# First full kernel: cross-attention plus MX-quantised gated FFN, hand-synchronised across five engines as one software-pipelined step loop

A Trainium2 kernel in raw Bass, reviewed for correctness before it was run.

## The reference

~~~python
import numpy as np
import jax
import jax.numpy as jnp
def _softmax(x, axis=-1):
    return jax.nn.softmax(x, axis=axis)
def _gelu(x):
    return jax.nn.gelu(x, approximate=True)
def _silu(x):
    return jax.nn.silu(x)
def _sigmoid(x):
    return jax.nn.sigmoid(x)
def _layernorm(x, axis=-1, eps=1e-05):
    m = jnp.mean(x, axis=axis, keepdims=True)
    v = jnp.var(x, axis=axis, keepdims=True)
    return (x - m) / jnp.sqrt(v + eps)
def _scatter_add(tgt, idx, src, axis=0):
    return tgt.at[idx].add(src)
def _segment_sum(src, seg, n):
    return jax.ops.segment_sum(src, seg, n)
kernel_name = 'mk_xattn_ffn_d1_seqx_r4_3600db'
def setup_inputs(seed: int=0):
    np.random.seed(seed)
    _w = jnp.asarray
    def _rec_inputs():
        import jax
        import jax.numpy as jnp
        _rk = jax.random.key(seed)
        x = 7.22e-05 + 1 * jax.random.normal(jax.random.fold_in(_rk, 1), (8, 256, 512), jnp.float32)
        _lenS = 256 - jax.random.randint(jax.random.fold_in(_rk, 7), (8,), 0, max(1, 256 // 4) + 1, jnp.int32)
        _lenS2 = 256 - jax.random.randint(jax.random.fold_in(_rk, 8), (8,), 0, max(1, 256 // 4) + 1, jnp.int32)
        _ctx_512P = jax.random.normal(jax.random.fold_in(_rk, 11), (8, 16, 128), jnp.float32)
        _ctx_512c = jax.random.dirichlet(jax.random.fold_in(_rk, 511), 0.3 * jnp.ones((16,), jnp.float32), (8, 256))
        _ctx_512t = jnp.einsum('bsk,bkd->bsd', _ctx_512c, _ctx_512P)
        _ctx_512t = _ctx_512t * jax.lax.rsqrt(jnp.mean(jnp.square(_ctx_512t)) + 1e-12) * 0.953939
        ctx_512 = -0.000514642 + 1.00011 * (_ctx_512t + 0.3 * jax.random.normal(jax.random.fold_in(_rk, 611), (8, 256, 128), jnp.float32))
        return (x, ctx_512)
    x, ctx_512 = _rec_inputs()
    def _L0_xattn_setup():
        import jax, jax.numpy as jnp
        import numpy as np
        import math
        NUM_Q_HEADS = 32
        NUM_KV_HEADS = 8
        key = jax.random.key(seed)
        k1, k2, k3 = jax.random.split(key, 3)
        B, S, E = (2, 512, 512)
        kv_E = NUM_KV_HEADS * (E // NUM_Q_HEADS)
        q = jax.random.normal(k1, (B, S, E), dtype=jnp.float32)
        k = jax.random.normal(k2, (B, S, kv_E), dtype=jnp.float32)
        v = jax.random.normal(k3, (B, S, kv_E), dtype=jnp.float32)
        return {'q': q, 'k': k, 'v': v}
    _L0_xattn_all = _L0_xattn_setup()
    _L0_xattn_in = {k: v for k, v in _L0_xattn_all.items() if k in ()}
    del _L0_xattn_all
    def _L0_ffn_setup():
        import jax, jax.numpy as jnp
        import numpy as np
        BLOCK = 32
        SCALE_EMAX = 127.0
        def _quantize_elem(x, ebits, mfrac, max_norm):
            ax = jnp.abs(x)
            priv = jnp.floor(jnp.log2(jnp.where(ax == 0, 1.0, ax)))
            min_exp = float(-2 ** (ebits - 1) + 2)
            priv = jnp.maximum(priv, min_exp)
            scale = jnp.exp2(priv - mfrac)
            q = jnp.round(x / scale) * scale
            return jnp.clip(q, -max_norm, max_norm)
        def _quantize_mx(x, ebits, mfrac, emax_elem, max_norm):
            shp = x.shape
            xb = x.reshape(shp[:-1] + (shp[-1] // BLOCK, BLOCK))
            amax = jnp.max(jnp.abs(xb), axis=-1, keepdims=True)
            sexp = jnp.floor(jnp.log2(jnp.where(amax == 0, 1.0, amax))) - emax_elem
            sexp = jnp.clip(sexp, -SCALE_EMAX, SCALE_EMAX)
            scale = jnp.exp2(sexp)
            q = _quantize_elem(xb / scale, ebits, mfrac, max_norm) * scale
            return q.reshape(shp)
        def _q_act(x):
            return _quantize_mx(x, 2, 3.0, 2.0, 7.5)
        def _q_w(w):
            return _quantize_mx(w, 2, 1.0, 2.0, 6.0)
        def _mx_linear(x, w):
            return jnp.einsum('bsh,oh->bso', _q_act(x), _q_w(w))
        key = jax.random.key(seed)
        k1, k2, k3, k4 = jax.random.split(key, 4)
        B, S, H, I = (1, 1024, 512, 2048)
        x = jax.random.normal(k1, (B, S, H), dtype=jnp.float32)
        w_gate = jax.random.normal(k2, (I, H), dtype=jnp.float32) * 0.02
        w_up = jax.random.normal(k3, (I, H), dtype=jnp.float32) * 0.02
        w_down = jax.random.normal(k4, (H, I), dtype=jnp.float32) * 0.02
        return {'x': x, 'w_gate': w_gate, 'w_up': w_up, 'w_down': w_down}
    _L0_ffn_all = _L0_ffn_setup()
    _L0_ffn_in = {k: v for k, v in _L0_ffn_all.items() if k in ('w_gate', 'w_up', 'w_down')}
    del _L0_ffn_all
    return {'x': x, 'ctx_512': ctx_512, 'L0_ffn_w_gate': _L0_ffn_in['w_gate'], 'L0_ffn_w_up': _L0_ffn_in['w_up'], 'L0_ffn_w_down': _L0_ffn_in['w_down']}
def reference(x, ctx_512, L0_ffn_w_gate, L0_ffn_w_up, L0_ffn_w_down):
    import jax
    import jax.numpy as jnp
    def _L0_xattn_ref(q, k, v):
        import jax, jax.numpy as jnp
        import numpy as np
        import math
        NUM_Q_HEADS = 32
        NUM_KV_HEADS = 8
        B, S, E = q.shape
        H, KV = (NUM_Q_HEADS, NUM_KV_HEADS)
        D = E // H
        G = H // KV
        scale = math.sqrt(D)
        qh = q.reshape(B, S, KV, G, D).transpose(0, 2, 3, 1, 4)
        kh = k.reshape(B, S, KV, D).transpose(0, 2, 1, 3)
        vh = v.reshape(B, S, KV, D).transpose(0, 2, 1, 3)
        scores = jnp.einsum('bkgsd,bktd->bkgst', qh, kh) / scale
        weights = jax.nn.softmax(scores, axis=-1)
        out = jnp.einsum('bkgst,bktd->bkgsd', weights, vh)
        return out.transpose(0, 3, 1, 2, 4).reshape(B, S, E)
    def _L0_ffn_ref(x, w_gate, w_up, w_down):
        import jax, jax.numpy as jnp
        import numpy as np
        BLOCK = 32
        SCALE_EMAX = 127.0
        def _quantize_elem(x, ebits, mfrac, max_norm):
            ax = jnp.abs(x)
            priv = jnp.floor(jnp.log2(jnp.where(ax == 0, 1.0, ax)))
            min_exp = float(-2 ** (ebits - 1) + 2)
            priv = jnp.maximum(priv, min_exp)
            scale = jnp.exp2(priv - mfrac)
            q = jnp.round(x / scale) * scale
            return jnp.clip(q, -max_norm, max_norm)
        def _quantize_mx(x, ebits, mfrac, emax_elem, max_norm):
            shp = x.shape
            xb = x.reshape(shp[:-1] + (shp[-1] // BLOCK, BLOCK))
            amax = jnp.max(jnp.abs(xb), axis=-1, keepdims=True)
            sexp = jnp.floor(jnp.log2(jnp.where(amax == 0, 1.0, amax))) - emax_elem
            sexp = jnp.clip(sexp, -SCALE_EMAX, SCALE_EMAX)
            scale = jnp.exp2(sexp)
            q = _quantize_elem(xb / scale, ebits, mfrac, max_norm) * scale
            return q.reshape(shp)
        def _q_act(x):
            return _quantize_mx(x, 2, 3.0, 2.0, 7.5)
        def _q_w(w):
            return _quantize_mx(w, 2, 1.0, 2.0, 6.0)
        def _mx_linear(x, w):
            return jnp.einsum('bsh,oh->bso', _q_act(x), _q_w(w))
        gate = _mx_linear(x, w_gate)
        up = _mx_linear(x, w_up)
        inter = jax.nn.silu(gate) * up
        return _mx_linear(inter, w_down)
    x = x + _L0_xattn_ref(_layernorm(x, axis=-1), ctx_512, ctx_512)
    x = x + _L0_ffn_ref(_layernorm(x, axis=-1), L0_ffn_w_gate, L0_ffn_w_up, L0_ffn_w_down)
    return x
_drawn_inputs = setup_inputs
def setup_inputs(seed=0):
    import zlib
    import numpy as np
    out = dict(_drawn_inputs(seed))
    spreads = {}
    factors = {}
    for name, (base, spread) in spreads.items():
        noise = np.random.default_rng([zlib.crc32(name.encode()), seed]).standard_normal(out[name].shape)
        drawn = base * np.exp(spread * noise) if base else spread * noise
        out[name] = jnp.asarray(drawn.astype(out[name].dtype))
    for name, factor in factors.items():
        out[name] = (out[name] * factor).astype(out[name].dtype)
    return out
~~~

## The kernel

A first version; none has passed the check yet.

The kernel computes layernorm, grouped cross-attention and a block-quantised SwiGLU FFN, with residuals, for eight batches on one core. Weights are quantised and transposed once into SBUF. A loop of skewed steps then overlaps q/k preparation, row maxima, exponentials, PV, the second layernorm and the FFN. Near-fp32 scores come from three-term bf16 splits of q, k and the negated row maximum, contracted over 99 rows. Activation rounding uses fp8e4 with the block scale chosen so that fp8's subnormal step equals the reference's smallest step.

~~~python
from contextlib import ExitStack
import numpy as np
import concourse.bass as bass
from concourse import mybir
F32, BF16, F8, U32 = mybir.dt.float32, mybir.dt.bfloat16, mybir.dt.float8e4, mybir.dt.uint32
ALU, ACT, AX = mybir.AluOpType, mybir.ActivationFunctionType, mybir.AxisListType
P = 128
B, S, E = 8, 256, 512
NC = S // P
CTX = 128
D = 16
H, KV = E // D, CTX // D
G = H // KV
I = 2048
EC, IC = E // P, I // P
IB = 512
NB = I // IB
Q_TERMS, K_TERMS = (0, 0, 0, 1, 1, 2), (0, 1, 2, 0, 1, 0)
KROWS = D * len(Q_TERMS)
MROWS = KROWS + 3
QW = E + CTX
BLK = 32
EPS = 1e-5
EXPONENT = 0x7F800000
TINY = 2.0 ** -100
LAG_EXP = 10
LAG_PV = LAG_EXP + 1
LAG_OT = LAG_EXP + 5
LAG_LN2 = LAG_EXP + 10
LAG_HT = LAG_LN2 + 2
LAG_FFN = LAG_LN2 + 3
LAG_DOWN = LAG_FFN + 2
STEPS = B * KV
def build(nc, x, ctx, w_gate, w_up, w_down, out):
    stack = ExitStack()
    with stack:
        def sb(name, shape, dt):
            return stack.enter_context(nc.sbuf_tensor(name, shape, dt))
        def ps(name, shape, dt=F32):
            return stack.enter_context(nc.psum_tensor(name, shape, dt))
        def sem(name):
            return stack.enter_context(nc.semaphore(name))
        wT = sb("wT", [P, 3, EC * I], BF16)
        xr = sb("xr", [P, B, NC, E], F32)
        arena = sb("arena", [P, 18432], F32)
        va = sb("va", [P, 4, NC, KV, 32], F32)
        qc = sb("qc", [P, NC, QW], F32)
        qres = sb("qres", [P, NC, QW], F32)
        qs = sb("qs", [P, 3, NC, QW], BF16)
        qTs = sb("qTs", [P, 3, QW // P, S], BF16)
        ident = sb("ident", [P, P], BF16)
        identf = sb("identf", [P, P], F32)
        neghalf = sb("neghalf", [P, NC], F32)
        stats = sb("stats", [P, NC, 6], F32)
        meanvar = sb("meanvar", [P, NC, 2], F32)
        veps = sb("veps", [P, NC], F32)
        rstd = sb("rstd", [P, NC], F32)
        nm = sb("nm", [P, 2, NC, H], F32)
        nres = sb("nres", [P, NC, H], F32)
        ns = sb("ns", [P, NC, 3, H], BF16)
        mT = sb("mT", [3 * H, S], BF16)
        rden = sb("rden", [P, 16], F32)
        att = sb("att", [P, 16, D], F32)
        stats2 = sb("stats2", [P, 6], F32)
        meanvar2 = sb("meanvar2", [P, 2], F32)
        veps2 = sb("veps2", [P, 1], F32)
        rstd2 = sb("rstd2", [P, 1], F32)
        y = sb("y", [P, E], F32)
        NBK = E // BLK
        ya_max, ya_exp, ya_scale, ya_inv = (sb(n, [P, NBK], F32) for n in ("ya_max", "ya_exp", "ya_scale", "ya_inv"))
        y8 = sb("y8", [P, E], F8)
        y8c = sb("y8c", [P, E], F8)
        yq = sb("yq", [P, E], BF16)
        hT = sb("hT", [P, 2, EC, P], BF16)
        th = sb("th", [P, IB], F32)
        upc = sb("upc", [P, IB], F32)
        gth = sb("gth", [P, IB], F32)
        u = sb("u", [P, IB], F32)
        u_max, u_exp, u_scale, u_inv = (sb(n, [P, IB // BLK], F32) for n in ("u_max", "u_exp", "u_scale", "u_inv"))
        u8 = sb("u8", [P, IB], F8)
        u8c = sb("u8c", [P, IB], F8)
        uq = sb("uq", [P, IB], BF16)
        uT = sb("uT", [P, 2, IB // P, P], BF16)
        def part(first, words, dt):
            v = arena[:, first:first + words]
            return v if dt == F32 else v.bitcast(dt)
        qT = [part(4096 * i, 4096, BF16).rearrange("p (h s) -> p h s", h=H) for i in range(2)]
        kT = [part(8192 + 1024 * i, 1024, BF16).rearrange("p (h s) -> p h s", h=KV) for i in range(4)]
        pt = [part(12288 + 2048 * i, 2048, F32).rearrange("p (t n) -> p t n", t=NC) for i in range(2)]
        oT = part(16384, 2048, F32).rearrange("p (g s) -> p g s", g=KV)
        CH = 2048
        wnat = [part(2048 * i, CH, F32) for i in range(2)]
        wy = [part(4096 + 2048 * i, CH, F32) for i in range(2)]
        wmag = part(8192, CH, F32)
        wsum = part(10240, CH, F32)
        wq = [part(12288 + 1024 * i, CH // 2, BF16) for i in range(2)]
        wqc = [part(14336 + 1024 * i, CH // 2, BF16) for i in range(2)]
        wqs = wq
        WB = CH // BLK
        wscale = [part(16384 + WB * i, WB, F32) for i in range(2)]
        winv = [part(16384 + 2 * WB + WB * i, WB, F32) for i in range(2)]
        wmax = part(16384 + 4 * WB, WB, F32)
        wexp = part(16384 + 5 * WB, WB, F32)
        smax = ps("smax", [P, 2, S])
        sexp = [ps(f"sexp{i}", [P, 2 * S]) for i in range(2)]
        gate_ps = ps("gate_ps", [P, IB])
        up_ps = ps("up_ps", [P, IB])
        down_ps = ps("down_ps", [P, E])
        abank = ps("abank", [P, 512])
        fbank = ps("fbank", [P, 512])
        abank_bf = abank[:, :].bitcast(BF16)
        fbank_bf = fbank[:, :].bitcast(BF16)
        wbank = [gate_ps[:, :].bitcast(BF16), up_ps[:, :].bitcast(BF16)]
        q_scratch = nc.dram_tensor("q_scratch", [B, 3, QW, S], BF16).ap()
        m_scratch = nc.dram_tensor("m_scratch", [B, 3, H * S], BF16).ap()
        x_loaded = [sem(f"x_loaded{b}") for b in range(B)]
        names = """ctx_loaded id_zero id_one idf_one va_zero va_one k_ones half_set
            w_max w_exp w_scaled w_inv w_norm w_mag w_bits w_sum w_rounded w_clipped w_scaledback w_transposed
            w_placed
            ln_stats ln_aggr ln_veps ln_rstd ln_done q_one q_res q_two q_three va_set q_transposed q_placed
            q_stored qT_low qT_high
            smax_ready max_done n_one n_res n_two n_three m_transposed m_placed m_stored m_loaded
            sexp_ready exp_done pv_done o_placed o_transposed den_done att_done x1_done
            l2_stats l2_aggr l2_veps l2_rstd l2_done ya_maxed ya_exped ya_scaled ya_inved y8_done y8c_done
            yq_done h_transposed h_placed
            gate_ready up_ready th_done upc_done gth_done u_done u_maxed u_exped u_scaled u_inved u8_done
            u8c_done uq_done u_transposed u_placed down_done out_done out_stored""".split()
        sm = {n: sem(n) for n in names}
        w_loaded = [sem(f"w_loaded{i}") for i in range(2)]
        def W(eng, name, n):
            if n > 0:
                eng.wait_ge(sm[name], n)
        weights = (w_gate, w_up, w_down)
        NCHUNK = 12
        def chunk_source(n):
            w, k = weights[n // 4], n % 4
            if n < 8:
                return w[k * 512:(k + 1) * 512, :].rearrange("(r p) h -> p r h", p=P)
            return w[k * P:(k + 1) * P, :].rearrange("p (r h) -> p r h", r=4)
        def stages(s, lag, every=1):
            k = s - lag
            return k if 0 <= k < STEPS else None
        PRE = 8
        LAST = STEPS + LAG_DOWN + 1
        block = stack.enter_context(nc.Block())
        @block.sync
        def _(sp):
            sp.dma_start(xr[:, 0], x[0].rearrange("(c p) e -> p c e", p=P)).then_inc(x_loaded[0], 16)
            for n in range(NCHUNK):
                if n >= 2:
                    W(sp, "w_norm", n - 1)
                    W(sp, "w_max", n - 1)
                sp.dma_start(wnat[n % 2].rearrange("p (r h) -> p r h", r=4), chunk_source(n)).then_inc(w_loaded[n % 2], 16)
                if 1 <= n < B:
                    sp.dma_start(xr[:, n], x[n].rearrange("(c p) e -> p c e", p=P)).then_inc(x_loaded[n], 16)
            for s in range(-PRE, LAST):
                b, k = (s + PRE) // KV, (s + PRE) % KV
                if b < B:
                    if k == 0:
                        W(sp, "q_res", b)
                        W(sp, "va_set", b)
                        W(sp, "q_one", b)
                        sp.dma_start(qc[:, :, E:QW], ctx[b].rearrange("(c p) e -> p c e", p=P)).then_inc(sm["ctx_loaded"], 16)
                    if k == 5:
                        W(sp, "q_placed", 6 * (b + 1))
                        sp.dma_start(q_scratch[b].rearrange("t (c r) s -> r (t c) s", r=P),
                                     qTs[:, :, :, :].rearrange("r t c s -> r (t c) s")).then_inc(sm["q_stored"], 16)
                        W(sp, "w_placed", 2 * NCHUNK)
                        W(sp, "w_scaledback", NCHUNK)
                        W(sp, "q_stored", 16 * (b + 1))
                        W(sp, "qT_low", 192 * b)
                        W(sp, "qT_high", 96 * b)
                        W(sp, "exp_done", 4 * (KV * (b - 2) + 4))
                        W(sp, "max_done", 4 * (KV * (b - 2) + 4))
                        for t in range(6):
                            rows = slice(D * t, D * t + D)
                            qsrc = q_scratch[b, Q_TERMS[t], 0:E, :].rearrange("(h d) s -> d h s", d=D)
                            ksrc = q_scratch[b, K_TERMS[t], E:QW, :].rearrange("(h d) s -> d h s", d=D)
                            sp.dma_start(qT[b % 2][rows, 0:16, :], qsrc[:, 0:16, :]).then_inc(sm["qT_low"], 16)
                            sp.dma_start(kT[b % 4][rows, :, :], ksrc).then_inc(sm["qT_low"], 16)
                if (s - 1) % KV == 0 and s > 1 or s == -1:
                    b2 = max(s - 1, 0) // KV
                    if b2 < B:
                        W(sp, "exp_done", 4 * KV * (b2 - 1))
                        for t in range(6):
                            rows = slice(D * t, D * t + D)
                            qsrc = q_scratch[b2, Q_TERMS[t], 0:E, :].rearrange("(h d) s -> d h s", d=D)
                            sp.dma_start(qT[b2 % 2][rows, 16:32, :], qsrc[:, 16:32, :]).then_inc(sm["qT_high"], 16)
                g = stages(s, KV)
                if g is not None and g % KV == 0:
                    b = g // KV
                    W(sp, "m_placed", b + 1)
                    sp.dma_start(m_scratch[b].rearrange("t (h s) -> (t h) s", s=S), mT[:, :]).then_inc(sm["m_stored"], 16)
                    W(sp, "m_stored", 16 * (b + 1))
                    sp.dma_start(qT[b % 2][KROWS:MROWS, :, :].rearrange("t h s -> t (h s)"), m_scratch[b]).then_inc(sm["m_loaded"], 16)
                v = stages(s, LAG_DOWN + 1)
                if v is not None and v % NB == NB - 1:
                    t = v // NB
                    W(sp, "out_done", t + 1)
                    sp.dma_start(out[t // NC, (t % NC) * P:(t % NC + 1) * P, :], xr[:, t // NC, t % NC]).then_inc(sm["out_stored"], 16)
            W(sp, "out_stored", 16 * B * NC)
        @block.gpsimd
        def _(pool):
            gp = nc.gpsimd
            gp.memset(ident[:, :], 0.0).then_inc(sm["id_zero"], 1)
            gp.memset(identf[:, :], 0.0).then_inc(sm["id_zero"], 1)
            W(pool, "id_zero", 2)
            for m, name in ((ident, "id_one"), (identf, "idf_one")):
                gp.affine_select(out=m[:, :], in_=m[:, :], compare_op=ALU.not_equal, fill=1.0, base=0,
                                 pattern=[[-1, P]], channel_multiplier=1).then_inc(sm[name], 1)
            gp.memset(neghalf[:, :], -0.5).then_inc(sm["half_set"], 1)
            gp.memset(va[:, :, :, :, :], 0.0).then_inc(sm["va_zero"], 1)
            W(pool, "va_zero", 1)
            gp.memset(va[:, :, :, :, D:D + 1], 1.0).then_inc(sm["va_one"], 1)
            W(pool, "va_one", 1)
            def bcast(t, n):
                return t.rearrange("p (n o) -> p n o", o=1).broadcast_to([P, n, BLK])
            for n in range(NCHUNK + 1):
                if n < NCHUNK:
                    pool.wait_ge(w_loaded[n % 2], 16 * (n // 2 + 1))
                    W(pool, "w_inv", n + 1)
                    W(pool, "w_rounded", n - 1)
                    gp.tensor_tensor(wy[n % 2].rearrange("p (n o) -> p n o", o=BLK),
                                     wnat[n % 2].rearrange("p (n o) -> p n o", o=BLK),
                                     bcast(winv[n % 2], WB), ALU.mult).then_inc(sm["w_norm"], 1)
                if n >= 1:
                    m = n - 1
                    W(pool, "w_clipped", m + 1)
                    gp.tensor_tensor(wqs[m % 2].rearrange("p (n o) -> p n o", o=BLK),
                                     wqc[m % 2].rearrange("p (n o) -> p n o", o=BLK),
                                     bcast(wscale[m % 2], WB), ALU.mult).then_inc(sm["w_scaledback"], 1)
            for s in range(-PRE, LAST):
                b, k = (s + PRE) // KV, (s + PRE) % KV
                v = stages(s, LAG_FFN + 1)
                if v is not None:
                    W(pool, "u_inved", v + 1)
                    W(pool, "u8c_done", v)
                    gp.tensor_tensor(u8[:, :].rearrange("p (n o) -> p n o", o=BLK), u[:, :].rearrange("p (n o) -> p n o", o=BLK),
                                     bcast(u_inv[:, :], IB // BLK), ALU.mult, saturate=False).then_inc(sm["u8_done"], 1)
                v = stages(s, LAG_FFN)
                if v is not None:
                    W(pool, "gth_done", v + 1)
                    W(pool, "upc_done", v + 1)
                    W(pool, "u8_done", v)
                    gp.tensor_tensor(u[:, :], gth[:, :], upc[:, :], ALU.mult).then_inc(sm["u_done"], 1)
                v = stages(s, LAG_FFN + 1)
                if v is not None:
                    W(pool, "u8c_done", v + 1)
                    W(pool, "u_transposed", v)
                    gp.tensor_tensor(uq[:, :].rearrange("p (n o) -> p n o", o=BLK), u8c[:, :].rearrange("p (n o) -> p n o", o=BLK),
                                     bcast(u_scale[:, :], IB // BLK), ALU.mult).then_inc(sm["uq_done"], 1)
                if b < B:
                    if k == 0:
                        W(pool, "half_set", 1)
                        W(pool, "ln_aggr", 2 * (b + 1))
                        gp.tensor_scalar(veps[:, :], meanvar[:, :, 1], EPS, None, ALU.add).then_inc(sm["ln_veps"], 1)
                        W(pool, "ln_veps", b + 1)
                        W(pool, "ln_done", 2 * b)
                        gp.tensor_tensor(rstd[:, :], veps[:, :], neghalf[:, :], ALU.pow).then_inc(sm["ln_rstd"], 1)
                    if k == 2:
                        W(pool, "q_one", b + 1)
                        W(pool, "q_two", b)
                        W(pool, "q_three", b)
                        gp.tensor_tensor(qres[:, :, :], qc[:, :, :], qs[:, 0], ALU.subtract).then_inc(sm["q_res"], 1)
                        W(pool, "pv_done", KV * (b - 3))
                        gp.tensor_copy(va[:, b % 4, :, :, 0:D], qc[:, :, E:QW].rearrange("p c (h d) -> p c h d", d=D)).then_inc(sm["va_set"], 1)
                    if k == 3:
                        W(pool, "q_two", b + 1)
                        W(pool, "q_transposed", 6 * b)
                        gp.tensor_tensor(qs[:, 2], qres[:, :, :], qs[:, 1], ALU.subtract).then_inc(sm["q_three"], 1)
                g = stages(s, KV)
                if g is not None and g % KV == 0:
                    b = g // KV
                    W(pool, "max_done", 4 * KV * (b + 1))
                    W(pool, "m_transposed", b)
                    gp.tensor_copy(ns[:, :, 0, :], nm[:, b % 2]).then_inc(sm["n_one"], 1)
                    W(pool, "n_one", b + 1)
                    gp.tensor_tensor(nres[:, :, :], nm[:, b % 2], ns[:, :, 0, :], ALU.subtract).then_inc(sm["n_res"], 1)
                    W(pool, "n_res", b + 1)
                    gp.tensor_copy(ns[:, :, 1, :], nres[:, :, :]).then_inc(sm["n_two"], 1)
                    W(pool, "n_two", b + 1)
                    gp.tensor_tensor(ns[:, :, 2, :], nres[:, :, :], ns[:, :, 1, :], ALU.subtract).then_inc(sm["n_three"], 1)
                o = stages(s, LAG_OT)
                if o is not None and o % 4 == 0:
                    b, hf = o // KV, o % KV // 4
                    for c in range(NC):
                        i = 4 * b + 2 * hf + c
                        W(pool, "att_done", i + 1)
                        gp.tensor_tensor(xr[:, b, c, hf * 256:hf * 256 + 256], xr[:, b, c, hf * 256:hf * 256 + 256],
                                         att[:, :, :].rearrange("p h d -> p (h d)"), ALU.add).then_inc(sm["x1_done"], 1)
                l = stages(s, LAG_LN2)
                if l is not None and l % 4 == 0:
                    t = l // 4
                    W(pool, "l2_aggr", t + 1)
                    gp.tensor_scalar(veps2[:, :], meanvar2[:, 1:2], EPS, None, ALU.add).then_inc(sm["l2_veps"], 1)
                    W(pool, "l2_veps", t + 1)
                    W(pool, "l2_done", t)
                    gp.tensor_tensor(rstd2[:, :], veps2[:, :], neghalf[:, 0:1], ALU.pow).then_inc(sm["l2_rstd"], 1)
                    W(pool, "ya_inved", t + 1)
                    W(pool, "y8c_done", t)
                    gp.tensor_tensor(y8[:, :].rearrange("p (n o) -> p n o", o=BLK), y[:, :].rearrange("p (n o) -> p n o", o=BLK),
                                     bcast(ya_inv[:, :], NBK), ALU.mult, saturate=False).then_inc(sm["y8_done"], 1)
                l = stages(s, LAG_LN2 + 1)
                if l is not None and l % 4 == 0:
                    t = l // 4
                    W(pool, "y8c_done", t + 1)
                    W(pool, "h_transposed", t)
                    gp.tensor_tensor(yq[:, :].rearrange("p (n o) -> p n o", o=BLK), y8c[:, :].rearrange("p (n o) -> p n o", o=BLK),
                                     bcast(ya_scale[:, :], NBK), ALU.mult).then_inc(sm["yq_done"], 1)
        @block.scalar
        def _(act):
            sc = nc.scalar
            wg = wT[:, :, :].rearrange("p w (c i) -> p w c i", c=EC)
            wd = wT[:, 2, :].rearrange("p (c o) -> p c o", c=IC)
            for n in range(NCHUNK):
                w, k = n // 4, n % 4
                for h in range(2):
                    W(act, "w_transposed", 2 * n + h + 1)
                    if w < 2:
                        sc.activation(wg[:, w, :, k * 512 + h * 256:k * 512 + h * 256 + 256].rearrange("p c (r i) -> p r c i", r=2),
                                      wbank[h].rearrange("p (r c i) -> p r c i", r=2, c=EC), ACT.Copy).then_inc(sm["w_placed"], 1)
                    else:
                        sc.activation(wd[:, 8 * h:8 * h + 8, k * P:k * P + P],
                                      wbank[h].rearrange("p (c i) -> p c i", c=8), ACT.Copy).then_inc(sm["w_placed"], 1)
            def exps(s, n):
                g = stages(s, LAG_EXP)
                if g is None:
                    return
                if n == 0:
                    W(act, "pv_done", g - 1)
                tc, hp = n // 2, n % 2
                W(act, "sexp_ready", 4 * g + n + 1)
                sc.activation(pt[g % 2][:, tc, hp * 512:hp * 512 + 512], sexp[n % 2][:, :], ACT.Exp,
                              scale=float(D) ** -0.5).then_inc(sm["exp_done"], 1)
            for s in range(-PRE, LAST):
                b, k = (s + PRE) // KV, (s + PRE) % KV
                exps(s, 0)
                v = stages(s, LAG_DOWN)
                if v is not None:
                    W(act, "u_transposed", v + 1)
                    W(act, "down_done", v - 1)
                    sc.activation(uT[:, v % 2].rearrange("p c i -> p (c i)"), fbank_bf[:, 0:IB], ACT.Copy).then_inc(sm["u_placed"], 1)
                exps(s, 1)
                v = stages(s, LAG_FFN)
                if v is not None:
                    W(act, "gate_ready", v + 1)
                    W(act, "gth_done", v)
                    sc.activation(th[:, :], gate_ps[:, :], ACT.Tanh, scale=0.5).then_inc(sm["th_done"], 1)
                exps(s, 2)
                if v is not None:
                    W(act, "up_ready", v + 1)
                    W(act, "u_done", v)
                    sc.activation(upc[:, :], up_ps[:, :], ACT.Copy, scale=0.5).then_inc(sm["upc_done"], 1)
                exps(s, 3)
                g = stages(s, LAG_PV)
                if g is not None:
                    W(act, "pv_done", g + 1)
                    W(act, "o_transposed", 4 * (g // KV - 1) + 2 * (g % KV // 4) + 2)
                    sc.activation(oT[:, g % KV, :], abank[:, 0:S], ACT.Copy).then_inc(sm["o_placed"], 1)
                if b < B:
                    if k == 1:
                        W(act, "ln_done", 2 * (b + 1))
                        W(act, "ctx_loaded", 16 * (b + 1))
                        W(act, "q_transposed", 6 * b)
                        sc.activation(qs[:, 0], qc[:, :, :], ACT.Copy).then_inc(sm["q_one"], 1)
                    if k == 2:
                        W(act, "q_res", b + 1)
                        sc.activation(qs[:, 1], qres[:, :, :], ACT.Copy).then_inc(sm["q_two"], 1)
                    if k in (3, 4):
                        for j in ((0, 1, 2), (3, 4, 5))[k - 3]:
                            p3, c = j // 2, j % 2
                            W(act, "q_transposed", 6 * b + j + 1)
                            if j == 0:
                                W(act, "q_stored", 16 * b)
                            sc.activation(qTs[:, p3, :, c * P:c * P + P], abank_bf[:, 0:QW].rearrange("p (c s) -> p c s", s=P),
                                          ACT.Copy).then_inc(sm["q_placed"], 1)
                g = stages(s, KV)
                if g is not None and g % KV == 0:
                    b = g // KV
                    W(act, "m_transposed", b + 1)
                    W(act, "m_stored", 16 * b)
                    sc.activation(mT[:, :], abank_bf[0:3 * H, 0:S], ACT.Copy).then_inc(sm["m_placed"], 1)
                h = stages(s, LAG_HT)
                if h is not None and h % 4 == 0:
                    t = h // 4
                    W(act, "h_transposed", t + 1)
                    W(act, "up_ready", NB * (t - 1))
                    sc.activation(hT[:, t % 2].rearrange("p c i -> p (c i)"), fbank_bf[:, 0:E], ACT.Copy).then_inc(sm["h_placed"], 1)
        @block.vector
        def _(dve):
            ve = nc.vector
            def block_max(out_, in_):
                return ve.tensor_reduce(out_, in_.rearrange("p (n o) -> p n o", o=BLK), AX.X, ALU.max,
                                        apply_absolute_value=True)
            def exponent(out_, in_):
                return ve.tensor_scalar(out_.bitcast(U32), in_.bitcast(U32), EXPONENT, None, ALU.bitwise_and)
            def weight_scale(n):
                dve.wait_ge(w_loaded[n % 2], 16 * (n // 2 + 1))
                block_max(wmax, wnat[n % 2]).then_inc(sm["w_max"], 1)
                W(dve, "w_max", n + 1)
                exponent(wexp, wmax).then_inc(sm["w_exp"], 1)
                W(dve, "w_exp", n + 1)
                W(dve, "w_scaledback", n - 1)
                ve.tensor_scalar(wscale[n % 2], wexp, TINY, 0.25, ALU.max, ALU.mult).then_inc(sm["w_scaled"], 1)
                W(dve, "w_scaled", n + 1)
                W(dve, "w_norm", n - 1)
                ve.reciprocal(winv[n % 2], wscale[n % 2]).then_inc(sm["w_inv"], 1)
            weight_scale(0)
            for n in range(NCHUNK):
                if n + 1 < NCHUNK:
                    weight_scale(n + 1)
                W(dve, "w_norm", n + 1)
                exponent(wmag, wy[n % 2]).then_inc(sm["w_bits"], 1)
                W(dve, "w_bits", n + 1)
                ve.tensor_scalar(wmag, wmag, 1.0, 1.5 * 2.0 ** 22, ALU.max, ALU.mult).then_inc(sm["w_mag"], 1)
                W(dve, "w_mag", n + 1)
                ve.tensor_tensor(wsum, wy[n % 2], wmag, ALU.add).then_inc(sm["w_sum"], 1)
                W(dve, "w_sum", n + 1)
                W(dve, "w_transposed", 2 * (n - 1))
                ve.tensor_tensor(wq[n % 2], wsum, wmag, ALU.subtract).then_inc(sm["w_rounded"], 1)
                W(dve, "w_rounded", n + 1)
                ve.tensor_scalar(wqc[n % 2], wq[n % 2], 6.0, -6.0, ALU.min, ALU.max).then_inc(sm["w_clipped"], 1)
            W(dve, "w_scaledback", NCHUNK)
            for i in range(4):
                ve.memset(kT[i][KROWS:MROWS, :, :], 1.0).then_inc(sm["k_ones"], 1)
            def row_max(s, n):
                g = stages(s, 0)
                if g is None:
                    return
                b, hp, c = g // KV, n // 2, n % 2
                if n == 0 and g % KV == 0:
                    W(dve, "n_res", b - 1)
                W(dve, "smax_ready", 4 * g + n + 1)
                h = G * (g % KV) + 2 * hp
                ve.tensor_reduce(nm[:, b % 2, c, h:h + 2], smax[:, :, :], AX.X, ALU.max, negate=True).then_inc(sm["max_done"], 1)
            for s in range(-PRE, LAST):
                b, k = (s + PRE) // KV, (s + PRE) % KV
                row_max(s, 0)
                v = stages(s, LAG_FFN + 1)
                if v is not None:
                    W(dve, "u_done", v + 1)
                    block_max(u_max[:, :], u[:, :]).then_inc(sm["u_maxed"], 1)
                    W(dve, "u_maxed", v + 1)
                    exponent(u_exp[:, :], u_max[:, :]).then_inc(sm["u_exped"], 1)
                    W(dve, "u_exped", v + 1)
                    W(dve, "uq_done", v)
                    ve.tensor_scalar(u_scale[:, :], u_exp[:, :], TINY, 16.0, ALU.max, ALU.mult).then_inc(sm["u_scaled"], 1)
                    W(dve, "u_scaled", v + 1)
                    W(dve, "u8_done", v)
                    ve.reciprocal(u_inv[:, :], u_scale[:, :]).then_inc(sm["u_inved"], 1)
                row_max(s, 1)
                v = stages(s, LAG_FFN)
                if v is not None:
                    W(dve, "th_done", v + 1)
                    W(dve, "u_done", v)
                    ve.scalar_tensor_tensor(gth[:, :], th[:, :], 1.0, gate_ps[:, :], ALU.add, ALU.mult).then_inc(sm["gth_done"], 1)
                row_max(s, 2)
                v = stages(s, LAG_FFN + 1)
                if v is not None:
                    W(dve, "u8_done", v + 1)
                    W(dve, "uq_done", v)
                    ve.tensor_scalar(u8c[:, :], u8[:, :], 7.5 / 64, -7.5 / 64, ALU.min, ALU.max, saturate=False).then_inc(sm["u8c_done"], 1)
                row_max(s, 3)
                v = stages(s, LAG_DOWN)
                if v is not None and v % NB == NB - 1:
                    t = v // NB
                    W(dve, "down_done", v + 1)
                    ve.tensor_tensor(xr[:, t // NC, t % NC], down_ps[:, :], xr[:, t // NC, t % NC], ALU.add).then_inc(sm["out_done"], 1)
                if b < B and k == 0:
                    dve.wait_ge(x_loaded[b], 16)
                    for c in range(NC):
                        W(dve, "ln_aggr", 2 * b)
                        ve.bn_stats(stats[:, c], xr[:, b, c]).then_inc(sm["ln_stats"], 1)
                    for c in range(NC):
                        W(dve, "ln_stats", 2 * b + c + 1)
                        W(dve, "ln_veps", b)
                        W(dve, "ln_done", 2 * b)
                        ve.bn_aggr(meanvar[:, c], stats[:, c]).then_inc(sm["ln_aggr"], 1)
                if b < B and k == 1:
                    W(dve, "ln_rstd", b + 1)
                    W(dve, "q_res", b)
                    W(dve, "q_one", b)
                    for c in range(NC):
                        ve.tensor_scalar(qc[:, c, 0:E], xr[:, b, c], meanvar[:, c, 0:1], rstd[:, c:c + 1],
                                         ALU.subtract, ALU.mult).then_inc(sm["ln_done"], 1)
                o = stages(s, LAG_OT)
                if o is not None and o % 4 == 0:
                    b, hf = o // KV, o % KV // 4
                    for c in range(NC):
                        i = 4 * b + 2 * hf + c
                        ot = abank[:, :].rearrange("p (h d) -> p h d", d=32)
                        W(dve, "o_transposed", i + 1)
                        W(dve, "att_done", i)
                        ve.reciprocal(rden[:, :], ot[:, :, D]).then_inc(sm["den_done"], 1)
                        W(dve, "den_done", i + 1)
                        W(dve, "x1_done", i)
                        ve.tensor_tensor(att[:, :, :], ot[:, :, 0:D],
                                         rden[:, :].rearrange("p (h o) -> p h o", o=1).broadcast_to([P, 16, D]),
                                         ALU.mult).then_inc(sm["att_done"], 1)
                l = stages(s, LAG_LN2)
                if l is not None and l % 4 == 0:
                    t = l // 4
                    xt = xr[:, t // NC, t % NC]
                    W(dve, "x1_done", 4 * (t // NC) + 4)
                    W(dve, "l2_aggr", t)
                    ve.bn_stats(stats2[:, :], xt).then_inc(sm["l2_stats"], 1)
                    W(dve, "l2_stats", t + 1)
                    W(dve, "l2_veps", t)
                    W(dve, "l2_done", t)
                    ve.bn_aggr(meanvar2[:, :], stats2[:, :]).then_inc(sm["l2_aggr"], 1)
                    W(dve, "l2_rstd", t + 1)
                    W(dve, "y8_done", t)
                    ve.tensor_scalar(y[:, :], xt, meanvar2[:, 0:1], rstd2[:, :], ALU.subtract, ALU.mult).then_inc(sm["l2_done"], 1)
                    W(dve, "l2_done", t + 1)
                    block_max(ya_max[:, :], y[:, :]).then_inc(sm["ya_maxed"], 1)
                    W(dve, "ya_maxed", t + 1)
                    exponent(ya_exp[:, :], ya_max[:, :]).then_inc(sm["ya_exped"], 1)
                    W(dve, "ya_exped", t + 1)
                    W(dve, "yq_done", t)
                    ve.tensor_scalar(ya_scale[:, :], ya_exp[:, :], TINY, 16.0, ALU.max, ALU.mult).then_inc(sm["ya_scaled"], 1)
                    W(dve, "ya_scaled", t + 1)
                    ve.reciprocal(ya_inv[:, :], ya_scale[:, :]).then_inc(sm["ya_inved"], 1)
                l = stages(s, LAG_LN2 + 1)
                if l is not None and l % 4 == 0:
                    t = l // 4
                    W(dve, "y8_done", t + 1)
                    W(dve, "yq_done", t)
                    ve.tensor_scalar(y8c[:, :], y8[:, :], 7.5 / 64, -7.5 / 64, ALU.min, ALU.max, saturate=False).then_inc(sm["y8c_done"], 1)
        @block.tensor
        def _(pe):
            te = nc.tensor
            W(pe, "id_one", 1)
            W(pe, "idf_one", 1)
            for n in range(NCHUNK):
                for h in range(2):
                    W(pe, "w_scaledback", n + 1)
                    W(pe, "w_placed", 2 * n - 1 + h)
                    for j in range(8):
                        col = (8 * h + j) * P
                        last = te.transpose(wbank[h][:, j * P:(j + 1) * P], wqs[n % 2][:, col:col + P], ident[:, :])
                    last.then_inc(sm["w_transposed"], 1)
            reader = {"abank": ("w_placed", 2 * NCHUNK), "fbank": ("w_placed", 2 * NCHUNK)}
            def claim(bank, name, n):
                W(pe, *reader[bank])
                reader[bank] = (name, n)
            def max_scores(s, n):
                g = stages(s, 0)
                if g is None:
                    return
                b, kv, hp, c = g // KV, g % KV, n // 2, n % 2
                if n == 0 and kv == 0:
                    W(pe, "qT_low", 192 * (b + 1))
                if n == 0 and kv == 4:
                    W(pe, "qT_high", 96 * (b + 1))
                W(pe, "max_done", 4 * g + n)
                for j in range(2):
                    last = te.matmul(smax[:, j, :], qT[b % 2][0:KROWS, G * kv + 2 * hp + j, c * P:c * P + P],
                                     kT[b % 4][0:KROWS, kv, :], start=True, stop=True)
                last.then_inc(sm["smax_ready"], 1)
            def exp_scores(s, n):
                g = stages(s, LAG_EXP)
                if g is None:
                    return
                b, kv, tc, hp = g // KV, g % KV, n // 2, n % 2
                if n == 0 and kv == 0:
                    W(pe, "k_ones", 4)
                    W(pe, "m_loaded", 16 * (b + 1))
                W(pe, "exp_done", 4 * g + n - 1)
                h = G * kv + 2 * hp
                te.matmul(sexp[n % 2][:, :], kT[b % 4][0:MROWS, kv, tc * P:tc * P + P],
                          qT[b % 2][0:MROWS, h:h + 2, :].rearrange("p h s -> p (h s)"), start=True, stop=True).then_inc(sm["sexp_ready"], 1)
            for s in range(-PRE, LAST):
                b, k = (s + PRE) // KV, (s + PRE) % KV
                exp_scores(s, 0)
                max_scores(s, 0)
                v = stages(s, LAG_DOWN)
                if v is not None:
                    W(pe, "uq_done", v + 1)
                    claim("fbank", "u_placed", v + 1)
                    for j in range(IB // P):
                        last = te.transpose(fbank_bf[:, j * P:(j + 1) * P], uq[:, j * P:(j + 1) * P], ident[:, :])
                    last.then_inc(sm["u_transposed"], 1)
                vf = stages(s, LAG_FFN)
                if vf is not None:
                    t, col = vf // NB, vf % NB * IB
                    W(pe, "h_placed", t + 1)
                    if vf == 0:
                        W(pe, "w_placed", 2 * NCHUNK)
                    W(pe, "gth_done", vf)
                    for c in range(EC):
                        last = te.matmul(gate_ps[:, :], hT[:, t % 2, c, :], wT[:, 0, c * I + col:c * I + col + IB],
                                         start=(c == 0), stop=(c == EC - 1))
                    last.then_inc(sm["gate_ready"], 1)
                exp_scores(s, 1)
                max_scores(s, 1)
                if vf is not None:
                    W(pe, "upc_done", vf)
                    for c in range(EC):
                        last = te.matmul(up_ps[:, :], hT[:, t % 2, c, :], wT[:, 1, c * I + col:c * I + col + IB],
                                         start=(c == 0), stop=(c == EC - 1))
                    last.then_inc(sm["up_ready"], 1)
                exp_scores(s, 2)
                max_scores(s, 2)
                g = stages(s, LAG_PV)
                if g is not None:
                    W(pe, "exp_done", 4 * g + 4)
                    W(pe, "va_set", g // KV + 1)
                    claim("abank", "o_placed", g + 1)
                    for tc in range(NC):
                        for j in range(G):
                            last = te.matmul(abank[32 * j:32 * j + 32, 0:S], va[:, g // KV % 4, tc, g % KV, :],
                                             pt[g % 2][:, tc, j * S:j * S + S], start=(tc == 0), stop=(tc == NC - 1))
                    last.then_inc(sm["pv_done"], 1)
                if v is not None:
                    blk = v % NB
                    W(pe, "u_placed", v + 1)
                    if blk == 0:
                        W(pe, "out_done", v // NB)
                    for j in range(IB // P):
                        c = blk * (IB // P) + j
                        last = te.matmul(down_ps[:, :], uT[:, v % 2, j, :], wT[:, 2, c * E:c * E + E],
                                         start=(c == 0), stop=(c == IC - 1))
                    last.then_inc(sm["down_done"], 1)
                exp_scores(s, 3)
                max_scores(s, 3)
                if b < B and k in (3, 4):
                    for j in ((0, 1, 2), (3, 4, 5))[k - 3]:
                        p3, c = j // 2, j % 2
                        W(pe, ("q_one", "q_two", "q_three")[p3], b + 1)
                        claim("abank", "q_placed", 6 * b + j + 1)
                        for q in range(QW // P):
                            last = te.transpose(abank_bf[:, q * P:q * P + P], qs[:, p3, c, q * P:q * P + P], ident[:, :])
                        last.then_inc(sm["q_transposed"], 1)
                g = stages(s, KV)
                if g is not None and g % KV == 0:
                    b = g // KV
                    W(pe, "n_three", b + 1)
                    claim("abank", "m_placed", b + 1)
                    for c in range(NC):
                        last = te.transpose(abank_bf[0:3 * H, c * P:c * P + P], ns[:, c].rearrange("p t h -> p (t h)"), ident[:, :])
                    last.then_inc(sm["m_transposed"], 1)
                o = stages(s, LAG_OT)
                if o is not None and o % 4 == 0:
                    b, hf = o // KV, o % KV // 4
                    W(pe, "o_placed", KV * b + 4 * hf + 4)
                    for c in range(NC):
                        i = 4 * b + 2 * hf + c
                        claim("abank", "att_done", i + 1)
                        for j in range(4):
                            last = te.transpose(abank[:, j * P:j * P + P], oT[:, 4 * hf + j, c * P:c * P + P], identf[:, :])
                        last.then_inc(sm["o_transposed"], 1)
                h = stages(s, LAG_HT)
                if h is not None and h % 4 == 0:
                    t = h // 4
                    W(pe, "yq_done", t + 1)
                    claim("fbank", "h_placed", t + 1)
                    for j in range(EC):
                        last = te.transpose(fbank_bf[:, j * P:j * P + P], yq[:, j * P:j * P + P], ident[:, :])
                    last.then_inc(sm["h_transposed"], 1)
_INS = ["x", "ctx_512", "L0_ffn_w_gate", "L0_ffn_w_up", "L0_ffn_w_down"]
def kernel(**inputs):
    import concourse.bacc as bacc
    from concourse.bass_utils import run_bass_kernel_spmd
    nc = bacc.Bacc("TRN2", target_bir_lowering=False, num_devices=1)
    arrays, args = {}, []
    for name in _INS:
        a = np.ascontiguousarray(inputs[name])
        arrays[f"in_{name}"] = a
        args.append(nc.dram_tensor(f"in_{name}", a.shape, mybir.dt.from_np(a.dtype), kind="ExternalInput").ap())
    args.append(nc.dram_tensor("out_0", (B, S, E), F32, kind="ExternalOutput").ap())
    build(nc, *args)
    r = run_bass_kernel_spmd(nc, [arrays], core_ids=[0])
    return r.results[0]["out_0"]
~~~

## The check

The check is the build for the chip, then a run in the instruction-level simulator with its race detector on. The run must end, and the outputs must be finite and agree with the reference within bounds. The ways it can end:

A. it passes
B. a data race: two accesses to the same memory (SBUF, PSUM or DRAM) that nothing orders, a PSUM bank conflict among them
C. a semaphore race: a wait that different increments can meet, or an increment or clear that is not ordered with a wait and can change what the wait sees
D. deadlock or hang: instructions wait on each other for ever, whether the build finds the cycle, the simulator stops, or the run times out
E. NaN or inf turns up in an output or on the way
F. wrong values: finite, but they differ from the reference by more than the check allows
G. a read of memory that was never written or still holds another tile's data, or an access out of bounds
H. the build refuses the kernel: no space, an operand or instruction that the hardware rules do not allow, or a check of the builder such as low-precision accumulation
I. the chip stops the program with an error

## The review, before the run

**Space.** SBUF tensors sum to about 212,032 bytes per partition, plus a few hundred for padding. The Trainium skill's SBUF page gives about 208 KiB (212,992) usable, so this fits narrowly. PSUM uses exactly eight banks: `smax`, two `sexp`, gate, up, down, `abank`, `fbank`. There are 96 semaphores.

**Arena reuse.** `qT` covers `wnat`/`wy`, and `kT` covers `wmag`/`wsum`. SP waits `w_placed` 24 and `w_scaledback` 12 before the first `qT` load. `pt` and `oT` are written by ACT after its own 24 placements, which follow PE's wait on `w_scaledback`. The DVE memset of `kT` rows 96–98 follows `w_scaledback` 12. Safe.

**Weight phase.** `wqs = wq` aliases the rounded and scaled-back buffers. Pool writes after `w_clipped`, and DVE rewrites after `w_transposed` 2(n-1). `wbank[h]` waits `w_placed` 2n-1+h, the exact count for the previous use. No cycle: `weight_scale(n+1)` needs `w_scaledback` n, which needs only DVE's trip n-1.

**qT/kT reuse.**
- Low heads for batch b load at s=8b-3 after `exp_done` 4(8(b-2)+4). That covers kv 0–3 of batch b-2.
- High heads load at s=8b+1 after `exp_done` 32(b-1). The m rows load at 8b+8, later in SP order.
- `kT` and `va` are four deep; `va` waits `pv_done` 8(b-3).

**DMA counts.** `qT_low` gets 12×16=192 per batch and `qT_high` 6×16=96; SP waits for all earlier ones before reissuing. `m_loaded` has no SP wait. However, ACT's next `m_placed` follows exponentials that required the previous load, so increments cannot mix. `out_stored` ends at 16×16=256.

**PSUM.**
- `claim` makes each `abank`/`fbank` use wait for the previous reader. `att_done` covers both DVE reads, because DVE waits `den_done` between them.
- `gate_ps` has two readers, serialised by `th_done` then `gth_done`.
- `sexp` waits 4g+n-1, right for two buffers; `smax` waits 4g+n, right for one.
- PV opens four accumulation groups in one bank, at partitions 0, 32, 64 and 96. The skill's PSUM page makes written bits independent per quadrant, so `start=(tc == 0)` does not disturb the others.

**Single buffers.** `u`, `u8`, `u8c`, `uq`, `gth`, `th`, `upc`, `y`, `att`, `rden`, `stats` and `nres` each have a wait on the last reader, directly or transitively. Same-engine dependencies are semaphored too.

**Deadlock.** Walking step s in order, each wait names work from an earlier step or from an earlier position in step s. The tight places are these:
- `u_placed` before the down matmuls needs `u_transposed`, issued earlier in the same PE step.
- The `abank` chain PV, q transposes, OT is consumed by ACT and DVE in the same order.
- Pool's LN2 section and DVE's alternate without a cycle.

LAST=90 reaches v=63 for the final store.

**Layouts and numerics.**
- Transposed weights land at c*I+i and c*E+o, as the matmuls read them. The head order in `oT` and `ot` matches the reference.
- The magic constant 1.5·2^22·2^priv gives step 2^(priv-1). Scale 16·2^e puts 1.0 at fp8's 2^-6, and 7.5/64 is representable.
- `(tanh+1)*g*(up/2)` equals silu times up.
- All 99 contraction rows are written, including ones and m rows; `va` is zeroed first.

**Least trust.** `abank[32 * j:32 * j + 32, 0:S]` with j=3 puts an fp32 matmul output at partition 96 and leaves the tile position to be inferred. The skill's tensor-engine page allows 0/32/64/96, but the builder might insist on more. Next come the narrow SBUF margin, the five-index `va` memset, and Pool's `pow` and fp8 outputs with `saturate=False`. These are acceptance questions; no ordering or arithmetic fault was found.

Chances: A 56%, B 7%, C 2%, D 4%, E 2%, F 7%, G 3%, H 18%, I 1%.

Forecast: A

## The result

The version passed the check.

## Why

No earlier version and no run with a part left out is shown. The pass decides the outcome; the reasons below come from the code. Every slip named is not run.

**Row maxima into `qT`.** For batch b, PE transposes the split maxima at the end of step 8b+8. ACT's `m_placed` follows, then SP's store, its `W(sp, "m_stored", 16 * (b + 1))` and the load of `qT[b % 2][KROWS:MROWS, :, :]`. PE first needs the rows at step 8b+10, through `W(pe, "m_loaded", 16 * (b + 1))`, because `LAG_EXP = 10`. With a lag of 8, PE would wait for `m_loaded` at the start of step 8b+8, ahead of its own transposes in that step, and would hang.

**Two `qT` buffers.** The old batch b-2 is released in halves.
- The low heads wait for `exp_done` 4(8(b-2)+4), which covers kv 0 to 3.
- The high heads wait for `4 * KV * (b2 - 1)`, every exponential of batch b-2.
- The maxima rows of batch b come later in SP's order, so the second wait covers them too.

A count one batch lower in either wait would let a load overwrite rows that PE still has to read.

**`abank`.** Four uses share it: PV, q transposes, maxima transposes and output transposes; inside PV, four accumulation groups are open at once. `claim` makes each use wait for the reader of the one before, in PE's code order. ACT's copies and DVE's reads stand in the same order, so the chain closes without a cycle. The four PV groups write `abank[32 * j:32 * j + 32, 0:S]`, one quadrant each, so a group's `start=(tc == 0)` does not clear another's bits. By the skill's PSUM page, two groups open at once in one bank and quadrant, each with its own `start`, would lose partial sums.

**Weight phase.** `wqs = wq` reuses the rounded buffer. Pool writes it after `w_clipped` m+1, when DVE has read it. DVE rewrites it after `W(dve, "w_transposed", 2 * (n - 1))`, which counts both halves of chunk n-2. One half fewer would race with PE.

**Shared DMA counts.** Twelve loads raise `qT_low` per batch. PE waits for the full 192(b+1), and SP waits for `192 * b` before issuing more, so no partial count can stand for a finished batch. `m_loaded` needs no such wait: ACT's next `m_placed` follows exponentials that needed the previous load.

**Rounding.** Activation scale 16·2^e maps the reference's 1.0 to fp8's 2^-6 and its step of 1/8 to fp8's subnormal step of 2^-9. A value that rounds to 8 becomes 8/64 and is then clipped to 7.5/64. For weights, 1.5·2^22·2^priv has an fp32 step of 2^(priv-1), which is the one-mantissa-bit step. A factor of 2^23 would double that step.

**Initialised reads.** `va` is zeroed before its ones column is set, and rows 96 to 98 of every `kT` are set to 1.0 before PE passes `W(pe, "k_ones", 4)`.

**Space.** The declared SBUF tensors sum to 212,032 bytes of about 212,992. One more `[P, IB]` fp32 tensor, 2,048 bytes, would exceed that figure.

The evidence does not give the output error, so the numerical margin is unknown. A value near a rounding tie may quantise differently from the reference; the pass shows only that such differences stayed within bounds. It also does not say which waits are redundant.

## On a chip

The simulator pass leaves open whether `Exp`, `Tanh`, Pool's `pow` and the fp8 writes with `saturate=False` round on a chip as they do in the simulator; a difference could move values across a quantisation step. The list of operations rests on the code; nothing shown measures their agreement with a chip or the margin to the check's bounds.

## The review in hindsight

The forecast was right. The deciding step was to work the reuse counts as numbers, such as "`sexp` waits 4g+n-1, right for two buffers; `smax` waits 4g+n, right for one", and to look for the hidden order behind `m_loaded`, which has no wait of its own on SP. The quadrant argument for PV closed another place where wrong sums could have arisen.

Two points are loose. "High heads load at s=8b+1" leaves out batch 0, whose load comes at s=-1 through `or s == -1`; the conclusion is unaffected. The deadlock paragraph states a general rule and lists tight places, but omits the maxima rows. There PE waits on a chain of Pool, PE, ACT and two DMAs, and the order is sound because PE's own transposes, in step 8b+8, stand before its wait in step 8b+10.

The 18% on H was uncertainty about acceptance: the inferred tile position at partition 96, the narrow SBUF margin, the `va` memset, `pow` and the fp8 outputs. The code could not settle these; the pass did.

## What to carry to other kernels

In a hand-synchronised pipeline, for each buffer write down the index of its previous use and check that the wait on its last reader reaches at least that index plus one, times the increments per use; do it again for parts released separately, such as half a buffer. Where a result leaves an engine and returns through other engines or DMA, check that the engine's own contribution stands before its wait in code order. When several DMAs share a semaphore, the waiter must ask for the full total, and something must stop the next group from being issued before that total is reached.
